# A change to a kernel

A Trainium2 kernel in raw Bass. Each change is traced through the code before it is run; then its result is given, and at the end why.

## The inputs

From the reference program:

~~~python
kernel_name = 'mk_xattn_ffn_d2_seqx_r8_625b05'
~~~

The reference program's inputs, by name, type and shape:

~~~text
x: float32 [32, 64, 256]
ctx_2048: float32 [32, 64, 256]
mask_BxS2_bk0: bool [32, 64]
L0_xattn_W_q: float32 [64, 64]
L0_xattn_W_k: float32 [64, 64]
L0_xattn_W_v: float32 [64, 64]
L0_xattn_W_o: float32 [64, 64]
L0_ffn_gate_w: float32 [16, 256]
L0_ffn_w1: float32 [16, 176, 256]
L0_ffn_b1: float32 [16, 176]
L0_ffn_w2: float32 [16, 256, 176]
L0_ffn_b2: float32 [16, 256]
L0_ffn_w3: float32 [16, 176, 256]
L0_ffn_b3: float32 [16, 176]
L0_ffn_sw1: float32 [352, 256]
L0_ffn_sb1: float32 [352]
L0_ffn_sw2: float32 [256, 352]
L0_ffn_sb2: float32 [256]
L0_ffn_sw3: float32 [352, 256]
L0_ffn_sb3: float32 [352]
L1_ffn_gate_w: float32 [256, 32]
L1_ffn_wg: float32 [32, 256, 96]
L1_ffn_wu: float32 [32, 256, 96]
L1_ffn_wd: float32 [32, 96, 256]
L1_ffn_sg: float32 [256, 192]
L1_ffn_su: float32 [256, 192]
L1_ffn_sd: float32 [192, 256]
~~~

## The kernel

This version passes the check below. Parts that the changes do not touch are left out, as marked.

~~~python
import concourse.bass as bass
from concourse import mybir
from contextlib import ExitStack
F32 = mybir.dt.float32
BF16 = mybir.dt.bfloat16
U32 = mybir.dt.uint32
I32 = mybir.dt.int32
U8 = mybir.dt.uint8
ALU = mybir.AluOpType
ACT = mybir.ActivationFunctionType
AX_X = mybir.AxisListType.X
P = 128
B, S, D = 32, 64, 256
TOKENS = B * S
NT = TOKENS // P
DC = D // P
HEADS, HD = 8, 32
# ... lines 18 to 20 left out
WEIGHT = D + 1
ROW = D + 2
LIST = TOKENS + P
RING = 8
# ... lines 25 to 27 left out
        self.n, self.experts, self.top, self.f, self.fchunk = n, experts, top, f, fchunk
        self.bias = bias
        self.shared, self.fs = shared, fs
# ... lines 31 to 41 left out
def exists(tile, count):
    return not isinstance(tile, int) or 0 <= tile < count
def wait_reuse(eng, sem, tile, lag, each=1):
    if not isinstance(tile, int) or tile - lag >= 0:
        eng.wait_ge(sem, (tile - lag + 1) * each)
def hold(eng, m):
    eng.sem_inc(m.s_held, 1)
def pipeline(eng, step, tiles, unroll, lead, lag, load=None):
# ... lines 50 to 80 left out
def program(nc, a, out):
    ctx = ExitStack()
    with ctx:
        def sb(name, shape, dt=F32):
            return ctx.enter_context(nc.sbuf_tensor(name, shape, dt))
        def sem(name):
            return nc.alloc_semaphore(name)
# ... lines 88 to 93 left out
        m.wq, m.wk, m.wv, m.wo = (m.w_att[:, i, :] for i in range(4))
# ... lines 95 to 101 stand in the diff
        m.upper = sb("upper", [P, P], BF16)
# ... lines 103 to 111 left out
        m.bank = [ctx.enter_context(nc.psum_tensor(f"bank{i}", [P, 512], F32)) for i in range(6)]
# ... lines 113 to 115 left out
        m.sem_weights = [sem("loaded_moe0"), sem("loaded_moe1")]
# ... lines 117 to 143 left out
    ctx = ExitStack()
    with ctx:
        def sem(name):
            return m.phase.take(name)
# ... lines 148 to 212 left out
Q, H = 0, 1
class Norms:
    def __init__(self, nc, ctx, m, name, h_lag):
        sb = lambda n, shape: ctx.enter_context(nc.sbuf_tensor(f"{name}_{n}", [P, 2] + shape, F32))
        sem = lambda n: m.phase.take(f"{name}_{n}")
# ... lines 218 to 223 left out
        self.s_out = [sem("normed_q"), sem("normed_h")]
    def tile(self, u, j, side):
        return tile_of(u, j, 1 if side == Q else -self.h_lag)[0:2]
    def sides(self, u, j):
        return [side for side in (Q, H) if exists(self.tile(u, j, side)[0], NT)]
def norm_stats(nc, dve, m, n, u, j, side, x):
    hold(dve, m)
    nc.vector.bn_stats(n.stats[:, j % 2, side, :], x).then_inc(n.s_stats[side], 1)
def norm_mean(nc, dve, m, n, u, j):
    for side in n.sides(u, j):
# ... lines 234 to 237 left out
    for side in n.sides(u, j):
# ... lines 239 to 241 left out
def norm_rstd(nc, pool, m, n, u, j):
    i = u * 2 + j
    if not n.sides(u, j):
        return
    for side in n.sides(u, j):
        wait_reuse(pool, n.s_out[side], n.tile(u, j, side)[0], 2)
    pool.wait_ge(n.s_var, i + 2)
    nc.gpsimd.tensor_tensor(n.rstd[:, j % 2, :], n.var[:, j % 2, :], m.mhalf[:, :], ALU.pow).then_inc(n.s_rstd, 1)
def norm_shift(nc, dve, m, n, u, j):
    if n.sides(u, j):
# ... lines 252 to 262 stand in the diff
    return m.x[:, bass.ds(t, 1), :].rearrange("p o n -> p (o n)")
class Router:
    def __init__(self, nc, ctx, m, l, bank):
        e, k = l.experts, l.top
        name = f"route{l.n}"
        sb = lambda n, shape, dt=F32: ctx.enter_context(nc.sbuf_tensor(f"{name}_{n}", [P, 2] + shape, dt))
        sem = lambda n: m.phase.take(f"{name}_{n}")
        self.l, self.bank = l, bank
        self.logits_ps = bank[:, 256:256 + e]
# ... lines 272 to 276 left out
        self.lg, self.top, self.negm = sb("logits", [e]), sb("top8", [8]), sb("neg_max", [1])
# ... lines 278 to 288 left out
        self.s_hT_ps, self.s_hT_sb, self.s_logits, self.s_lg, self.s_top, self.s_negm = sem("hT_ps"), sem("hT_sb"), sem("logits"), sem("lg"), sem("top"), sem("negm")
        self.s_idx, self.s_oh, self.s_sel, self.s_cum, self.s_rank, self.s_place = sem("idx"), sem("oh"), sem("sel"), sem("cum"), sem("rank"), sem("place")
        self.s_prod, self.s_slot, self.s_exps, self.s_w1, self.s_w2, self.s_w3 = sem("prod"), sem("slot"), sem("exps"), sem("w1"), sem("w2"), sem("w3")
        self.s_w4, self.s_weights, self.s_cwprod, self.s_cw, self.s_rows, self.s_dest = sem("w4"), sem("weights"), sem("cwprod"), sem("cw"), sem("rows"), sem("dest")
        self.s_sent = [sem("sent_even"), sem("sent_odd")]
        self.s_cwT_ps, self.s_cwT = sem("weightsT_ps"), sem("weightsT_sb")
# ... lines 295 to 297 left out
        self.ends, self.le, self.step, self.ls = tb("ends", [P, e]), tb("le", [P, e]), tb("step", [P, e]), tb("le_step", [P, e])
        self.onesf = tb("ones", [P, e])
        self.col = tb("col", [P, 4])
def first_small(eng, m, t):
    if isinstance(t, int) and t == 0:
        eng.wait_ge(m.sem_small, m.small_count)
def router_pe_transpose(nc, pe, m, r, h, s_h, t, b):
    pe.wait_ge(s_h, t + 1)
    wait_reuse(pe, r.s_hT_sb, t, 1)
# ... lines 307 to 313 stand in the diff
def router_act_hT(nc, act, m, r, s_gu, t, b):
    act.wait_ge(r.s_hT_ps, t + 1)
    wait_reuse(act, s_gu, t, 2)
    nc.scalar.activation(r.hT[:, b, :, :], r.bank[:, 0:D].rearrange("p (c n) -> p c n", c=DC), ACT.Copy).then_inc(r.s_hT_sb, 1)
def router_pe_logits(nc, pe, m, r, t, b):
    pe.wait_ge(r.s_hT_sb, t + 1)
    for c in range(DC):
        last = nc.tensor.matmul(r.logits_ps, r.hT[:, b, c, :], m.gate[r.l.n][:, c, :], start=(c == 0), stop=(c == DC - 1))
    last.then_inc(r.s_logits, 1)
def router_dve_top(nc, dve, m, r, t, b):
    v = nc.vector
    dve.wait_ge(r.s_logits, t + 1)
    wait_reuse(dve, r.s_exps, t, 2)
    v.tensor_copy(r.lg[:, b, :], r.logits_ps).then_inc(r.s_lg, 1)
    dve.wait_ge(r.s_lg, t + 1)
    hold(dve, m)
    v.max(r.top[:, b, :], r.lg[:, b, :]).then_inc(r.s_top, 1)
def router_dve_index(nc, dve, m, r, t, b):
    v = nc.vector
    dve.wait_ge(r.s_top, t + 1)
    hold(dve, m)
    v.max_index(r.idx[:, b, :], r.top[:, b, :], r.lg[:, b, :]).then_inc(r.s_idx, 1)
    v.tensor_scalar(r.negm[:, b, :], r.top[:, b, 0:1], -1.0, None, ALU.mult).then_inc(r.s_negm, 1)
def router_dve_onehot(nc, dve, m, r, t, b):
    l = r.l
    dve.wait_ge(r.s_idx, t + 1)
    nc.vector.tensor_tensor(r.oh[:, b, :, :], m.iota_e[l.n][:, :, :], r.idx[:, b, 0:l.top].unsqueeze(2).to_broadcast([P, l.top, l.experts]),
                            ALU.is_equal).then_inc(r.s_oh, 1)
def router_dve_chosen(nc, dve, m, r, t, b):
    dve.wait_ge(r.s_oh, t + 1)
    with nc.allow_low_precision("sums of ones"):
        nc.vector.tensor_reduce(r.sel[:, b, :], r.oh[:, b, :, :].rearrange("p k e -> p e k"), AX_X, ALU.add).then_inc(r.s_sel, 1)
def router_act_exps(nc, act, m, r, t, b):
# ... lines 347 to 349 left out
    if l.n == 0:
        nc.scalar.activation(r.ex[:, b, :], r.lg[:, b, :], ACT.Exp, bias=r.negm[:, b, :], accum_out=r.sum[:, b, :])
        nc.scalar.activation(r.ew[:, b, :], r.top[:, b, 0:l.top], ACT.Exp, bias=r.negm[:, b, :]).then_inc(r.s_exps, 1)
    else:
        nc.scalar.activation(r.ew[:, b, :], r.top[:, b, 0:l.top], ACT.Exp, scale=-1.0).then_inc(r.s_exps, 1)
def router_pe_rank(nc, pe, m, r, t, b):
    pe.wait_ge(r.s_sel, t + 1)
    pe.wait_ge(r.s_cum, t + 1)
    nc.tensor.matmul(r.rank_ps, m.upper[:, :], r.sel[:, b, :], start=True, stop=False)
    nc.tensor.matmul(r.rank_ps, m.ones[:, :], r.cum[:, :], start=False, stop=True).then_inc(r.s_rank, 1)
def router_dve_place(nc, dve, m, r, t, b, u):
# ... lines 361 to 366 stand in the diff
    dve.wait_ge(r.s_place, t + 1)
    v.tensor_tensor(r.prod[:, b, :, :], r.oh[:, b, :, :], r.place[:, b, :].unsqueeze(1).to_broadcast([P, k, e]), ALU.mult).then_inc(r.s_prod, 1)
# ... lines 369 to 371 left out
    else:
        v.tensor_scalar(r.wt[:, b, :], r.ew[:, b, :], 1.0, None, ALU.add).then_inc(r.s_w1, 1)
    dve.wait_ge(r.s_prod, t + 1)
    if not isinstance(t, int) or t >= 2:
# ... lines 376 to 400 left out
def router_act_rows(nc, act, m, r, h, t, b, u):
    k = r.l.top
    if not isinstance(t, int) or t >= 2:
        act.wait_ge(r.s_sent[b], u * (16 * k))
    nc.scalar.activation(r.pay[:, b, :, 0:D], h[:, b, :].unsqueeze(1).to_broadcast([P, k, D]), ACT.Copy).then_inc(r.s_rows, 1)
# ... lines 406 to 414 left out
def router_pe_weights(nc, pe, m, r, t, b):
    pe.wait_ge(r.s_cw, t + 1)
    wait_reuse(pe, r.s_cwT, t, 1)
    nc.tensor.matmul(r.cwT_ps, r.cw[:, b, :], m.ident[:, :], start=True, stop=True).then_inc(r.s_cwT_ps, 1)
def router_act_weights(nc, act, m, r, s_z, t, b):
    act.wait_ge(r.s_cwT_ps, t + 1)
    wait_reuse(act, s_z, t, 2)
    nc.scalar.activation(r.cwT[:, b, :], r.cwT_ps, ACT.Copy).then_inc(r.s_cwT, 1)
# ... lines 423 to 428 left out
        last = nc.tensor.matmul(r.bank[0:1, n * P:(n + 1) * P], r.col[:, n:n + 1], m.ident[:, :], start=True, stop=True)
    last.then_inc(r.s_rows_ps, 1)
TABLE_STEPS = 11
def router_dve_tables(nc, dve, m, r):
# ... lines 433 to 460 left out
    v.scalar_tensor_tensor(m.tab[:, 1, parts], r.tf[0:1, :], float(P), m.list0[l.n][0:1, :], ALU.mult, ALU.add).then_inc(r.s_tables, 1)
    dve.wait_ge(r.s_tables, 1)
def tile_of(u, j, by, unroll=2):
    uu, jj = shifted(u, j, by, unroll)
    return uu * unroll + jj, jj, uu
class Shared:
    def __init__(self, nc, ctx, m, l):
        name = f"shared{l.n}"
# ... lines 469 to 480 stand in the diff
            for d in range(DC):
                last = nc.tensor.matmul(bank[0:fs, c * P:(c + 1) * P], m.sw_in[s.l.n][:, d, half * s.l.fs + f0:half * s.l.fs + f0 + fs], r.hT[:, b, d, :],
                                        start=(d == 0), stop=(d == DC - 1))
# ... lines 484 to 505 stand in the diff
    for half in range(2):
        cols = slice(half * P, half * P + P)
        if l.bias:
            nc.tensor.matmul(s.out[:, half, :], r.cwT[:, b, :], m.b2[:, cols], start=True, stop=False)
        for c, (f0, fs) in enumerate(l.shared):
            last = nc.tensor.matmul(s.out[:, half, :], s.hid[0:fs, b, c, :], m.sw_out[l.n][0:fs, c, cols],
                                    start=(c == 0 and not l.bias), stop=(c == s.chunks - 1))
    last.then_inc(s.s_z, 1)
def shared_dve_add(nc, dve, m, s, t):
    dve.wait_ge(s.s_z, t + 1)
    tokens = token_rows(m, t).rearrange("p (h n) -> p h n", h=2)
    nc.vector.tensor_tensor(tokens, s.out, tokens, ALU.add).then_inc(s.s_x, 1)
def attend_heads(nc, m, a):
    l = LAYERS[0]
    ctx = ExitStack()
    with ctx:
        def sb(name, shape, dt=F32):
            return ctx.enter_context(nc.sbuf_tensor(name, shape, dt))
        def sem(name):
            return m.phase.take(name)
# ... lines 526 to 532 stand in the diff
        kB = sb("kB", [P, 2, DC, 2, HC, S])
# ... lines 534 to 536 left out
        on, z = sb("attended", [P, 2, D]), sb("q_less_attended", [P, 2, D])
# ... lines 538 to 544 stand in the diff
        s_pT, s_pT_sb, s_o, s_rec, s_on, s_z = sem("probsT_ps"), sem("probsT_sb"), sem("attended_ps"), sem("recip_done"), sem("attended_sb"), sem("z_done")
        s_y, s_x1 = sem("y_ps"), sem("x1_done")
        BH = P // HC
        with nc.Block() as block:
            @block.tensor
            def _(pe):
                mm = nc.tensor.matmul
                def project_qk(t, b, u):
                    pe.wait_ge(s_ctx[b], u * 16 + 16)
                    pe.wait_ge(n.s_out[Q], t + 1)
                    wait_reuse(pe, s_q_sb, t, 1)
                    wait_reuse(pe, s_k_sb, t, 1)
                    for c in range(DC):
                        mm(q_ps[:, c * P:(c + 1) * P], n.out[Q][:, b, c * P:(c + 1) * P], m.wq, start=True, stop=True)
                        last = mm(k_ps[:, c * P:(c + 1) * P], ctxt[:, b, c * P:(c + 1) * P], m.wk, start=True, stop=True)
# ... lines 560 to 566 stand in the diff
                    pe.wait_ge(s_k_sb, t + 1)
                    wait_reuse(pe, s_sub, t, 1)
                    for batch in range(2):
                        for c in range(DC):
                            last = mm(s_ps[64 * batch:64 * batch + 64, c * 256:(c + 1) * 256], qT[:, b, c, batch, :],
                                      kB[:, b, c, batch, :, :], start=True, stop=True)
                    last.then_inc(s_sc, 1)
                def turn_probs(t, b):
                    pe.wait_ge(s_exp, t + 1)
                    wait_reuse(pe, s_pT_sb, t, 1)
                    for g in range(4):
                        last = nc.tensor.transpose(pT_ps[:, g * P:(g + 1) * P], pr[:, b, g * P:(g + 1) * P], m.ident[:, :])
                    last.then_inc(s_pT, 1)
                def attend(t, b):
                    pe.wait_ge(s_pT_sb, t + 1)
                    pe.wait_ge(s_v_sb, t + 1)
                    wait_reuse(pe, s_on, t, 1, 2)
                    w = 2 * HD + 2
                    for batch in range(2):
                        for g in range(4):
                            last = mm(o_ps[64 * batch:64 * batch + 64, g * w:(g + 1) * w],
                                      pT[:, b, g * P + 64 * batch:g * P + 64 * batch + 64], vB[:, b, batch, g, :], start=True, stop=True)
                    last.then_inc(s_o, 1)
# ... lines 590 to 629 stand in the diff
                copy = lambda o, i: nc.scalar.activation(o, i, ACT.Copy)
                def keep_qk(t, b):
                    act.wait_ge(s_qk, t + 1)
                    wait_reuse(act, s_sc, t, 2)
                    copy(qT[:, b, :, :, :], q_ps[:, 0:D].rearrange("p (c a s) -> p c a s", c=DC, a=2)).then_inc(s_q_sb, 1)
                    for h in range(HC):
                        rows = slice(BH * h, BH * h + BH)
                        last = copy(kB[rows, b, :, :, h, :], k_ps[rows, 0:D].rearrange("p (c a s) -> p c a s", c=DC, a=2))
                    last.then_inc(s_k_sb, 1)
                def keep_probsT(t, b):
                    act.wait_ge(s_pT, t + 1)
                    wait_reuse(act, s_o, t, 2)
                    copy(pT[:, b, :], pT_ps[:, :]).then_inc(s_pT_sb, 1)
                def exps(t, b):
# ... lines 644 to 675 stand in the diff
                    pool.wait_ge(s_on, 2 * t + 2)
                    wait_reuse(pool, s_y, t, 2)
# ... lines 678 to 690 stand in the diff
            def _(dve):
                v = nc.vector
                def keep_v(t, b):
                    dve.wait_ge(s_v, t + 1)
                    wait_reuse(dve, s_o, t, 2)
                    for batch in range(2):
                        for par in range(2):
                            src = v_ps[64 * batch:64 * batch + 64, :].rearrange("p (g h n) -> p g h n", g=4, h=2)[:, :, par, :]
                            last = v.tensor_copy(vB[64 * par:64 * par + 64, b, batch, :, HD * par:HD * par + HD], src)
# ... lines 700 to 710 left out
                def recip_sums(t, b):
                    dve.wait_ge(s_o, t + 1)
                    v.reciprocal(rec[:, b, :].rearrange("p (g h) -> p g h", g=4), attended[:, :, 2 * HD:w]).then_inc(s_rec, 1)
                def divide(t, b, par):
                    dve.wait_ge(s_rec, t + 1)
                    wait_reuse(dve, s_z, t, 2)
                    v.tensor_tensor(on[:, b, :].rearrange("p (g h n) -> p g h n", g=4, h=2)[:, :, par, :], attended[:, :, HD * par:HD * par + HD],
                                    rec[:, b, :].rearrange("p (g h) -> p g h", g=4)[:, :, par:par + 1].to_broadcast([P, 4, HD]), ALU.mult).then_inc(s_on, 1)
                def residual(t):
                    dve.wait_ge(s_y, t + 1)
                    v.tensor_tensor(token_rows(m, t), y_ps[:, 0:D], token_rows(m, t), ALU.add).then_inc(s_x1, 1)
                def step(u, j):
# ... lines 723 to 766 stand in the diff
                dve.wait_ge(s_init, 2)
                for par in range(2):
                    last = v.memset(vB[64 * par:64 * par + 64, :, :, :, 2 * HD + par:2 * HD + par + 1], 1.0)
                last.then_inc(s_init, 1)
# ... lines 771 to 777 stand in the diff
                def load_tokens(t, b):
                    wait_reuse(sp, n.s_stats[Q], t, 2)
# ... lines 780 to 783 left out
                def step(u, j):
                    t0, b0, _u = tile_of(u, j, 2)
# ... lines 786 to 793 left out
def experts(nc, m, l):
    ctx = ExitStack()
    with ctx:
        def sb(name, shape, dt=F32):
            return ctx.enter_context(nc.sbuf_tensor(f"moe{l.n}_{name}", shape, dt))
        def sem(name):
            return m.phase.take(f"moe{l.n}_{name}")
# ... lines 801 to 805 left out
        gu, sil, hid = sb("gate_up", [P, 2, 2 * f]), sb("silu", [P, 2, f]), sb("hidden", [P, 2, f])
        s_in, s_out = [sem(f"rows_in{i}") for i in range(RING)], [sem(f"rows_out{i}") for i in range(RING)]
        s_xT_ps, s_xT, s_gu_ps, s_gu = sem("rowsT_ps"), sem("rowsT_sb"), sem("gate_up_ps"), sem("gate_up_sb")
        s_sil, s_hid, s_hT_ps, s_hT, s_y_ps, s_y = sem("silu_done"), sem("hidden_done"), sem("hiddenT_ps"), sem("hiddenT_sb"), sem("y_ps"), sem("y_done")
        s_tail = sem("tails_zeroed")
        with nc.Block() as block:
# ... lines 812 to 950 left out
            def _(pool):
# ... lines 952 to 960 left out
                for k in range(RING):
                    pool.wait_ge(s_out[k], 16 * (n // RING))
def attend_masked(nc, m, a):
    l0, l = LAYERS
    ctx = ExitStack()
    with ctx:
        def sb(name, shape, dt=F32):
            return ctx.enter_context(nc.sbuf_tensor("masked_" + name, shape, dt))
# ... lines 969 to 975 stand in the diff
        qT, kT, pT = sb("qT", [P, 2, D]), sb("kT", [P, 2, D]), sb("probsT", [P, 2, P])
# ... lines 977 to 984 left out
        s_qT, s_qT_sb, s_kT_sb, s_sc, s_sm, s_filled, s_max, s_exp = (
            sem("qT_ps"), sem("qT_sb"), sem("kT_sb"), sem("scores_ps"), sem("scores_sb"), sem("scores_filled"), sem("row_max"), sem("probs_done"))
        s_rec, s_valid, s_pT, s_pT_sb, s_o, s_x = sem("recip_done"), sem("scale_done"), sem("probsT_ps"), sem("probsT_sb"), sem("out_ps"), sem("x_done")
        with nc.Block() as block:
# ... lines 989 to 1012 left out
            def _(pe):
# ... lines 1014 to 1033 left out
                def turn_probs(t, b):
                    pe.wait_ge(s_exp, t + 1)
                    wait_reuse(pe, s_pT_sb, t, 1)
                    nc.tensor.transpose(pT_ps[:, 0:P], pr[:, b, :], m.ident[:, :]).then_inc(s_pT, 1)
                def attend(t, b, u):
                    pe.wait_ge(s_val[b], u * 16 + 16)
                    pe.wait_ge(s_pT_sb, t + 1)
                    wait_reuse(pe, s_x, t, 1)
# ... lines 1042 to 1068 stand in the diff
                copy = lambda o, i: nc.scalar.activation(o, i, ACT.Copy)
                def keep_qT(t, b):
                    act.wait_ge(s_qT, t + 1)
                    wait_reuse(act, s_sc, t, 2)
                    copy(qT[:, b, :], qT_ps[:, 0:D]).then_inc(s_qT_sb, 1)
                def exps(t, b):
# ... lines 1075 to 1077 left out
                    for batch in range(2):
                        rows = slice(64 * batch, 64 * batch + 64)
                        last = nc.scalar.activation(pr[rows, b, 64 * batch:64 * batch + 64], sm[rows, b, :], ACT.Exp,
                                                    bias=negmax[rows, b, :], accum_out=sums[rows, b, :])
                    last.then_inc(s_exp, 1)
                def keep_pT(t, b):
# ... lines 1084 to 1122 stand in the diff
            def _(dve):
                v = nc.vector
                def add_results(t, b, u):
                    dve.wait_ge(s_res[b], u * 16 + 16)
                    v.tensor_tensor(token_rows(m, t), token_rows(m, t), res[:, b, 0:D], ALU.add).then_inc(s_add, 1)
                    dve.wait_ge(s_add, t + 1)
                    v.tensor_tensor(token_rows(m, t), token_rows(m, t), res[:, b, D:2 * D], ALU.add).then_inc(s_sum, 1)
# ... lines 1130 to 1133 left out
                def mask_scores(t, b):
                    dve.wait_ge(s_sc, t + 1)
                    wait_reuse(dve, s_exp, t, 2)
                    v.scalar_tensor_tensor(sm[:, b, :], s_ps[:, 0:S], float(D) ** -0.5, keep[:, bass.ds(t, 1), :].rearrange("p o s -> p (o s)"),
                                           ALU.mult, ALU.mult).then_inc(s_sm, 1)
                    dve.wait_ge(s_sm, t + 1)
# ... lines 1140 to 1188 stand in the diff
                dve.wait_ge(s_mask, 1)
                v.tensor_scalar(fill[:, :, :], keep[:, :, :], -1.0, 1e30, ALU.add, ALU.mult)
# ... lines 1191 to 1197 stand in the diff
    ctx = ExitStack()
    with ctx:
        def sem(name):
            return m.phase.take("finish_" + name)
        res = ctx.enter_context(nc.sbuf_tensor("finish_results", [P, 2, l.top * D], F32))
        part = ctx.enter_context(nc.sbuf_tensor("finish_sums", [P, 2, 3 * D], F32))
        s_res = [sem("results_even"), sem("results_odd")]
        s_a, s_b, s_c, s_d = sem("six_to_three"), sem("three_to_two"), sem("two_to_one"), sem("summed")
        s_out = sem("stored")
# ... lines 1207 to 1271 left out
~~~

## The check

Each version is built for the chip and then run in the instruction-level simulator with its race detector on. The run must end, and the outputs must be finite and agree with the reference within bounds. A version can fail by a data race, a semaphore race, a deadlock, NaN or inf, wrong values, a read of memory that it has not written, or a refusal by the build. The simulator fills memory that was never written with NaN and refuses most reads of bytes that still belong to an earlier tile.

## Change 1, to the kernel above

~~~diff
--- before.py
+++ after.py
@@ -95,7 +95,7 @@
         m.gate = [sb("gate0", [P, DC, 16]), sb("gate1", [P, DC, 32])]
         m.sw_in = [sb("sw_in0", [P, DC, 704]), sb("sw_in1", [P, DC, 384])]
         m.sw_out = [sb("sw_out0", [P, 3, D]), sb("sw_out1", [96, 2, D])]
-        m.sbias = sb("sbias", [P, 3, 2])
+        m.sbias = sb("sbias", [P, 3, 3])
         m.b2 = sb("b2", [17, D])
         m.mask8 = sb("mask8", [P, NT, S], U8)
         m.ident = sb("ident", [P, P])
@@ -252,11 +252,12 @@
         dve.wait_ge(n.s_rstd, u * 2 + j + 2)
         nc.vector.scalar_tensor_tensor(n.shift[:, j % 2, :], n.mv[:, j % 2, :, 0], -1.0, n.rstd[:, j % 2, :],
                                        ALU.mult, ALU.mult).then_inc(n.s_shift, 1)
-def norm_apply(nc, act, n, u, j, side, x, readers):
+def norm_apply(nc, act, m, n, u, j, side, x, readers):
     t, b = n.tile(u, j, side)
     act.wait_ge(n.s_shift, u * 2 + j + 2)
     for sem in readers:
         wait_reuse(act, sem, t, 2)
+    hold(act, m)
     nc.scalar.activation(n.out[side][:, b, :], x, ACT.Identity, bias=n.shift[:, j % 2, side:side + 1],
                          scale=n.rstd[:, j % 2, side:side + 1]).then_inc(n.s_out[side], 1)
 def token_rows(m, t):
@@ -307,7 +308,7 @@
     wait_reuse(pe, r.s_lg, t, 1)
     wait_reuse(pe, r.s_place, t, 1)
     if r.l.bias:
-        wait_reuse(pe, r.s_cwT, t, 1)
+        wait_reuse(pe, r.s_cwT, t, 2)
     for c in range(DC):
         last = nc.tensor.transpose(r.bank[:, c * P:(c + 1) * P], h[:, b, c * P:(c + 1) * P], m.ident[:, :])
     last.then_inc(r.s_hT_ps, 1)
@@ -361,6 +362,8 @@
     v, l = nc.vector, r.l
     e, k = l.experts, l.top
     dve.wait_ge(r.s_rank, t + 1)
+    if l.bias:
+        wait_reuse(dve, r.s_cwT, t, 1)
     v.tensor_tensor(r.place[:, b, :], r.rank_ps, m.list0[l.n][:, :], ALU.add).then_inc(r.s_place, 1)
     with nc.allow_low_precision("counts up to the number of tiles"):
         v.tensor_tensor(r.cum[:, :], r.cum[:, :], r.sel[:, b, :], ALU.add).then_inc(r.s_cum, 1)
@@ -469,12 +472,17 @@
         sem = lambda n: m.phase.take(f"{name}_{n}")
         self.l, self.chunks = l, len(l.shared)
         self.gates, self.ups, self.out = m.pair[:, 0, :], m.pair[:, 1, :], m.pair[:, :, 3 * P:4 * P]
-        self.act = ctx.enter_context(nc.sbuf_tensor(f"{name}_silu", [P, 2, self.chunks, P], F32))
+        self.act = ctx.enter_context(nc.sbuf_tensor(f"{name}_tanh", [P, 2, self.chunks, P], F32))
         self.hid = ctx.enter_context(nc.sbuf_tensor(f"{name}_hidden", [P, 2, self.chunks, P], F32))
-        self.s_gu, self.s_act, self.s_hid, self.s_z, self.s_x = sem("gate_up_ps"), sem("silu_done"), sem("hidden_done"), sem("out_ps"), sem("added")
-        self.groups = [slice(c, c + 1) for c in range(self.chunks)] if l.bias else [slice(0, self.chunks)]
+        self.s_gu, self.s_act, self.s_hid, self.s_z, self.s_x = sem("gate_up_ps"), sem("tanh_done"), sem("hidden_done"), sem("out_ps"), sem("added")
+        self.s_one, self.s_silu = sem("tanh_and_one"), sem("silu_done")
+        self.groups = self.chunks if l.bias else 1
+        if l.bias:
+            self.biased = ctx.enter_context(nc.sbuf_tensor(f"{name}_gates", [P, 2, self.chunks, P], F32))
+    def places(self, bank):
+        return bank[0:self.l.shared[0][1], 0:self.chunks * P].rearrange("p (c n) -> p c n", c=self.chunks)
 def shared_pe_in(nc, pe, m, s, r, t, b):
-    wait_reuse(pe, s.s_hid, t, 1, len(s.groups))
+    wait_reuse(pe, s.s_hid, t, 1, s.groups)
     wait_reuse(pe, s.s_x, t, 1)
     for c, (f0, fs) in enumerate(s.l.shared):
         for half, bank in ((0, s.gates), (1, s.ups)):
@@ -484,22 +492,38 @@
     last.then_inc(s.s_gu, 1)
 def shared_act(nc, act, m, s, t, b):
     act.wait_ge(s.s_gu, t + 1)
-    wait_reuse(act, s.s_hid, t, 2, len(s.groups))
-    for g in s.groups:
-        fs = s.l.shared[g.start][1]
-        bias = m.sbias[0:fs, g.start, 0:1] if s.l.bias else 0.0
-        nc.scalar.activation(s.act[0:fs, b, g, :].rearrange("p c n -> p (c n)"), s.gates[0:fs, g.start * P:g.stop * P], ACT.Silu, bias=bias).then_inc(s.s_act, 1)
+    wait_reuse(act, s.s_hid, t, 2, s.groups)
+    if s.l.bias:
+        for c, (f0, fs) in enumerate(s.l.shared):
+            gate = s.gates[0:fs, c * P:(c + 1) * P]
+            nc.scalar.activation(s.act[0:fs, b, c, :], gate, ACT.Tanh, bias=m.sbias[0:fs, c, 2:3], scale=0.5)
+            last = nc.scalar.activation(s.biased[0:fs, b, c, :], gate, ACT.Identity, bias=m.sbias[0:fs, c, 0:1])
+        last.then_inc(s.s_act, 1)
+    else:
+        fs = s.l.shared[0][1]
+        nc.scalar.activation(s.act[0:fs, b, :, :], s.places(s.gates), ACT.Tanh, scale=0.5).then_inc(s.s_act, 1)
+def shared_pool_silu(nc, pool, m, s, t, b):
+    pool.wait_ge(s.s_act, t + 1)
+    hold(pool, m)
+    nc.gpsimd.tensor_scalar(s.act[:, b, :, :], s.act[:, b, :, :], 1.0, 0.0, ALU.add, ALU.add).then_inc(s.s_one, 1)
+    pool.wait_ge(s.s_one, t + 1)
+    nc.gpsimd.tensor_tensor(s.act[:, b, :, :], s.act[:, b, :, :], s.biased[:, b, :, :], ALU.mult).then_inc(s.s_silu, 1)
 def shared_dve_hidden(nc, dve, m, s, t, b):
     wait_reuse(dve, s.s_z, t, 2)
-    for n, g in enumerate(s.groups):
-        fs = s.l.shared[g.start][1]
-        dve.wait_ge(s.s_act, t * len(s.groups) + (n + 1))
-        bias = m.sbias[0:fs, g.start, 1:2] if s.l.bias else 0.0
-        nc.vector.scalar_tensor_tensor(s.hid[0:fs, b, g, :].rearrange("p c n -> p (c n)"), s.ups[0:fs, g.start * P:g.stop * P], bias,
-                                       s.act[0:fs, b, g, :].rearrange("p c n -> p (c n)"), ALU.add, ALU.mult).then_inc(s.s_hid, 1)
+    if s.l.bias:
+        dve.wait_ge(s.s_silu, t + 1)
+        for c, (f0, fs) in enumerate(s.l.shared):
+            nc.vector.scalar_tensor_tensor(s.hid[0:fs, b, c, :], s.ups[0:fs, c * P:(c + 1) * P], m.sbias[0:fs, c, 1:2],
+                                           s.act[0:fs, b, c, :], ALU.add, ALU.mult).then_inc(s.s_hid, 1)
+    else:
+        fs = s.l.shared[0][1]
+        dve.wait_ge(s.s_act, t + 1)
+        nc.vector.scalar_tensor_tensor(s.act[0:fs, b, :, :], s.act[0:fs, b, :, :], 1.0, s.places(s.gates), ALU.add, ALU.mult).then_inc(s.s_silu, 1)
+        dve.wait_ge(s.s_silu, t + 1)
+        nc.vector.tensor_tensor(s.hid[0:fs, b, :, :], s.act[0:fs, b, :, :], s.places(s.ups), ALU.mult).then_inc(s.s_hid, 1)
 def shared_pe_out(nc, pe, m, s, r, t, b):
     l = s.l
-    pe.wait_ge(s.s_hid, (t + 1) * len(s.groups))
+    pe.wait_ge(s.s_hid, (t + 1) * s.groups)
     wait_reuse(pe, s.s_x, t, 1)
     if l.bias:
         pe.wait_ge(r.s_cwT, t + 1)
@@ -526,7 +550,7 @@
         q_ps, k_ps = m.bank[0][:, 0:D], m.bank[0][:, D:2 * D]
         v_ps, y_ps = m.bank[1][:, 0:D], m.bank[1][:, D:2 * D]
         s_ps, pT_ps, o_ps, h_ps = m.bank[2:6]
-        n = Norms(nc, ctx, m, "norm0", 2)
+        n = Norms(nc, ctx, m, "norm0", 1)
         r = Router(nc, ctx, m, l, h_ps)
         sh = Shared(nc, ctx, m, l)
         qT = sb("qT", [P, 2, DC, 2, S])
@@ -538,7 +562,7 @@
         ctxt = sb("context", [P, 2, D])
         s_init = sem("att_zeroed")
         s_ctx, s_in = [sem("context_even"), sem("context_odd")], [sem("tokens_even"), sem("tokens_odd")]
-        s_bias = m.sem_weights[0]
+        s_bias, s_halved = m.sem_weights[0], sem("weights_halved")
         s_qk, s_v = sem("qk_ps"), sem("v_ps")
         s_q_sb, s_k_sb, s_v_sb = sem("q_sb"), sem("k_sb"), sem("v_sb")
         s_sc, s_max, s_sub, s_exp = sem("scores_ps"), sem("row_max"), sem("scores_less_max"), sem("probs_done")
@@ -560,7 +584,7 @@
                     last.then_inc(s_qk, 1)
                 def project_v(t, b):
                     wait_reuse(pe, s_v_sb, t, 1)
-                    wait_reuse(pe, s_x1, t, 2)
+                    wait_reuse(pe, s_x1, t, 1)
                     mm(v_ps, m.wv, ctxt[:, b, :], start=True, stop=True).then_inc(s_v, 1)
                 def scores(t, b):
                     pe.wait_ge(s_q_sb, t + 1)
@@ -590,40 +614,40 @@
                 def output(t, b):
                     pe.wait_ge(s_z, t + 1)
                     wait_reuse(pe, s_x1, t, 1)
-                    pe.wait_ge(s_v_sb, min(t + 2, NT) if isinstance(t, int) else t + 2)
+                    pe.wait_ge(s_v_sb, t + 1)
                     mm(y_ps[:, 0:D], m.wo, z[:, b, :], start=True, stop=True).then_inc(s_y, 1)
                 def step(u, j):
                     t, b, u0 = tile_of(u, j, 0)
                     t1, b1, _u = tile_of(u, j, -1)
                     t2, b2, _u = tile_of(u, j, -2)
                     t3, b3, _u = tile_of(u, j, -3)
-                    t4, b4, _u = tile_of(u, j, -4)
                     if exists(t2, NT):
-                        output(t2, b2)
+                        router_pe_rank(nc, pe, m, r, t2, b2)
                     if exists(t, NT):
                         project_qk(t, b, u0)
-                    if exists(t4, NT):
-                        router_pe_weights(nc, pe, m, r, t4, b4)
-                    if exists(t1, NT):
-                        turn_probs(t1, b1)
                     if exists(t3, NT):
-                        first_small(pe, m, t3)
-                        router_pe_transpose(nc, pe, m, r, n.out[H], n.s_out[H], t3, b3)
-                    if exists(t, NT):
-                        project_v(t, b)
-                    if exists(t4, NT):
-                        shared_pe_out(nc, pe, m, sh, r, t4, b4)
-                    if exists(t3, NT):
-                        router_pe_logits(nc, pe, m, r, t3, b3)
-                    if exists(t1, NT):
-                        attend(t1, b1)
+                        router_pe_weights(nc, pe, m, r, t3, b3)
+                    if exists(t1, NT):
+                        output(t1, b1)
                     if exists(t, NT):
                         scores(t, b)
                     if exists(t3, NT):
-                        router_pe_rank(nc, pe, m, r, t3, b3)
-                        shared_pe_in(nc, pe, m, sh, r, t3, b3)
+                        shared_pe_out(nc, pe, m, sh, r, t3, b3)
+                    if exists(t, NT):
+                        project_v(t, b)
+                    if exists(t1, NT):
+                        first_small(pe, m, t1)
+                        router_pe_transpose(nc, pe, m, r, n.out[H], n.s_out[H], t1, b1)
+                    if exists(t, NT):
+                        turn_probs(t, b)
+                    if exists(t1, NT):
+                        router_pe_logits(nc, pe, m, r, t1, b1)
+                    if exists(t, NT):
+                        attend(t, b)
+                    if exists(t2, NT):
+                        shared_pe_in(nc, pe, m, sh, r, t2, b2)
                 pe.wait_ge(s_init, 3)
-                pipeline(pe, step, NT, 2, 0, 4)
+                pipeline(pe, step, NT, 2, 0, 3)
                 router_pe_tables(nc, pe, m, r)
             @block.scalar
             def _(act):
@@ -644,32 +668,35 @@
                     act.wait_ge(s_sub, t + 1)
                     wait_reuse(act, s_pT, t, 2)
                     nc.scalar.activation(pr[:, b, :], sm[:, b, :], ACT.Exp, scale=float(HD) ** -0.5).then_inc(s_exp, 1)
+                def apply(u, j, side, readers):
+                    if side in n.sides(u, j):
+                        norm_apply(nc, act, m, n, u, j, side, token_rows(m, n.tile(u, j, side)[0]), readers)
                 def step(u, j):
                     t, b, _u = tile_of(u, j, 0)
                     t1, b1, _u = tile_of(u, j, -1)
-                    t3, b3, u3 = tile_of(u, j, -3)
-                    t4, b4, _u = tile_of(u, j, -4)
+                    t2, b2, u2 = tile_of(u, j, -2)
+                    t3, b3, _u = tile_of(u, j, -3)
                     if exists(t, NT):
                         keep_qk(t, b)
-                    if exists(t4, NT):
-                        router_act_weights(nc, act, m, r, sh.s_z, t4, b4)
-                    if exists(t1, NT):
-                        keep_probsT(t1, b1)
                     if exists(t3, NT):
-                        first_small(act, m, t3)
-                        router_act_hT(nc, act, m, r, sh.s_gu, t3, b3)
-                    for side, readers in ((Q, [s_qk, s_z]), (H, [r.s_hT_ps, r.s_rows])):
-                        if side in n.sides(u, j):
-                            norm_apply(nc, act, n, u, j, side, token_rows(m, n.tile(u, j, side)[0]), readers)
-                    if exists(t3, NT):
-                        router_act_exps(nc, act, m, r, t3, b3)
-                        router_act_rows(nc, act, m, r, n.out[H], t3, b3, u3)
+                        router_act_weights(nc, act, m, r, sh.s_z, t3, b3)
+                        if isinstance(t3, int) and t3 == 0:
+                            act.wait_ge(s_halved, 1)
+                        shared_act(nc, act, m, sh, t3, b3)
+                    if exists(t2, NT):
+                        router_act_exps(nc, act, m, r, t2, b2)
+                        router_act_rows(nc, act, m, r, n.out[H], t2, b2, u2)
+                    apply(u, j, H, [r.s_hT_ps, r.s_rows])
                     if exists(t, NT):
                         exps(t, b)
-                    if exists(t3, NT):
-                        shared_act(nc, act, m, sh, t3, b3)
+                    if exists(t1, NT):
+                        first_small(act, m, t1)
+                        router_act_hT(nc, act, m, r, sh.s_gu, t1, b1)
+                    apply(u, j, Q, [s_qk, s_z])
+                    if exists(t, NT):
+                        keep_probsT(t, b)
                 act.wait_ge(s_init, 3)
-                pipeline(act, step, NT, 2, 1, 4)
+                pipeline(act, step, NT, 2, 1, 3)
             @block.gpsimd
             def _(pool):
                 def subtract(t, b):
@@ -678,13 +705,15 @@
                     nc.gpsimd.tensor_tensor(z[:, b, :], n.out[Q][:, b, :], on[:, b, :], ALU.subtract).then_inc(s_z, 1)
                 def step(u, j):
                     t1, b1, _u = tile_of(u, j, -1)
-                    t4, b4, _u = tile_of(u, j, -4)
-                    if exists(t4, NT):
-                        router_pool_send(nc, pool, m, r, t4, b4, range(l.top))
+                    t3, b3, _u = tile_of(u, j, -3)
+                    if exists(t1, NT):
+                        subtract(t1, b1)
+                    if exists(t3, NT):
+                        shared_pool_silu(nc, pool, m, sh, t3, b3)
                     norm_rstd(nc, pool, m, n, u, j)
-                    if exists(t1, NT):
-                        subtract(t1, b1)
-                pipeline(pool, step, NT, 2, 1, 4)
+                    if exists(t3, NT):
+                        router_pool_send(nc, pool, m, r, t3, b3, range(l.top))
+                pipeline(pool, step, NT, 2, 1, 3)
                 for b in range(2):
                     pool.wait_ge(r.s_sent[b], 16 * l.top * NT // 2)
             @block.vector
@@ -723,44 +752,48 @@
                     t0, b0, u0 = tile_of(u, j, 1)
                     t, b, _u = tile_of(u, j, 0)
                     t1, b1, _u = tile_of(u, j, -1)
-                    t2, b2, _u = tile_of(u, j, -2)
-                    t3, b3, u3 = tile_of(u, j, -3)
-                    t4, b4, _u = tile_of(u, j, -4)
+                    t2, b2, u2 = tile_of(u, j, -2)
+                    t3, b3, _u = tile_of(u, j, -3)
+                    if exists(t1, NT):
+                        recip_sums(t1, b1)
+                        divide(t1, b1, 0)
+                        divide(t1, b1, 1)
                     if exists(t2, NT):
-                        residual(t2)
+                        router_dve_place(nc, dve, m, r, t2, b2, u2)
+                    if exists(t1, NT):
+                        residual(t1)
                     if exists(t0, NT):
                         dve.wait_ge(s_in[b0], u0 * 16 + 16)
                         norm_stats(nc, dve, m, n, u, j, Q, token_rows(m, t0))
-                    if exists(t2, NT):
-                        dve.wait_ge(s_x1, t2 + 1)
-                        norm_stats(nc, dve, m, n, u, j, H, token_rows(m, t2))
+                    if exists(t1, NT):
+                        dve.wait_ge(s_x1, t1 + 1)
+                        norm_stats(nc, dve, m, n, u, j, H, token_rows(m, t1))
                     norm_mean(nc, dve, m, n, u, j)
                     norm_var(nc, dve, m, n, u, j)
-                    if exists(t, NT):
-                        keep_v(t, b)
+                    if exists(t3, NT):
+                        shared_dve_hidden(nc, dve, m, sh, t3, b3)
                     norm_shift(nc, dve, m, n, u, j)
-                    if exists(t3, NT):
-                        first_small(dve, m, t3)
-                        router_dve_top(nc, dve, m, r, t3, b3)
-                    if exists(t4, NT):
-                        shared_dve_add(nc, dve, m, sh, t4)
-                    if exists(t1, NT):
-                        recip_sums(t1, b1)
-                    if exists(t3, NT):
-                        router_dve_index(nc, dve, m, r, t3, b3)
-                    if exists(t1, NT):
-                        divide(t1, b1, 0)
-                    if exists(t3, NT):
-                        router_dve_onehot(nc, dve, m, r, t3, b3)
-                    if exists(t1, NT):
-                        divide(t1, b1, 1)
-                    if exists(t3, NT):
-                        router_dve_chosen(nc, dve, m, r, t3, b3)
                     if exists(t, NT):
                         scores_less_max(t, b)
                     if exists(t3, NT):
-                        router_dve_place(nc, dve, m, r, t3, b3, u3)
-                        shared_dve_hidden(nc, dve, m, sh, t3, b3)
+                        shared_dve_add(nc, dve, m, sh, t3)
+                    if exists(t, NT):
+                        keep_v(t, b)
+                    if exists(t1, NT):
+                        first_small(dve, m, t1)
+                        if isinstance(t1, int) and t1 == 0:
+                            halve()
+                        router_dve_top(nc, dve, m, r, t1, b1)
+                        router_dve_index(nc, dve, m, r, t1, b1)
+                        router_dve_onehot(nc, dve, m, r, t1, b1)
+                        router_dve_chosen(nc, dve, m, r, t1, b1)
+                def halve():
+                    for c, (f0, fs) in enumerate(l.shared):
+                        v.tensor_scalar(m.sbias[0:fs, c, 2:3], m.sbias[0:fs, c, 0:1], 0.5, None, ALU.mult)
+                        v.tensor_scalar(m.sw_out[0][0:fs, c, :], m.sw_out[0][0:fs, c, :], 0.5, None, ALU.mult)
+                    v.tensor_scalar(m.sw_out[1][:, :, :], m.sw_out[1][:, :, :], 0.5, None, ALU.mult).then_inc(s_halved, 1)
+                v.memset(sh.act[:, :, :, :], 0.0)
+                v.memset(sh.biased[:, :, :, :], 0.0)
                 v.memset(n.mv[:, :, :, :], 1.0)
                 for op in (v.memset(kB[:, :, :, :, :, :], 0.0), v.memset(vB[:, :, :, :, :], 0.0)):
                     op.then_inc(s_init, 1)
@@ -771,7 +804,7 @@
                 dve.wait_ge(s_init, 3)
                 v.memset(r.cw[:, :, 16:17], 1.0)
                 v.memset(r.cum[:, :], 0.0).then_inc(r.s_cum, 1)
-                pipeline(dve, step, NT, 2, 1, 4)
+                pipeline(dve, step, NT, 2, 1, 3)
                 router_dve_tables(nc, dve, m, r)
             @block.sync
             def _(sp):
@@ -969,7 +1002,7 @@
         def sem(name):
             return m.phase.take("masked_" + name)
         qT_ps, kT_ps, s_ps, pT_ps, o_ps, h_ps = m.bank
-        n = Norms(nc, ctx, m, "norm1", 1)
+        n = Norms(nc, ctx, m, "norm1", 0)
         r = Router(nc, ctx, m, l, h_ps)
         sh = Shared(nc, ctx, m, l)
         res = sb("results", [P, 2, l0.top * D])
@@ -1042,27 +1075,28 @@
                     mm(o_ps[:, 0:D], pT[:, b, :], val[:, b, :], start=True, stop=True).then_inc(s_o, 1)
                 def step(u, j):
                     t, b, u0 = tile_of(u, j, 0)
-                    t1, b1, u1 = tile_of(u, j, -1)
+                    t1, b1, _u = tile_of(u, j, -1)
                     t2, b2, _u = tile_of(u, j, -2)
-                    t3, b3, _u = tile_of(u, j, -3)
                     if exists(t, NT):
                         turn(t, b, u0)
                     if exists(t1, NT):
-                        turn_probs(t1, b1)
+                        router_pe_transpose(nc, pe, m, r, n.out[H], n.s_out[H], t1, b1)
                     if exists(t2, NT):
-                        router_pe_transpose(nc, pe, m, r, n.out[H], n.s_out[H], t2, b2)
-                    if exists(t3, NT):
-                        shared_pe_out(nc, pe, m, sh, r, t3, b3)
+                        shared_pe_out(nc, pe, m, sh, r, t2, b2)
                     if exists(t, NT):
                         scores(t, b)
                     if exists(t1, NT):
-                        attend(t1, b1, u1)
-                    if exists(t2, NT):
-                        router_pe_logits(nc, pe, m, r, t2, b2)
-                        router_pe_rank(nc, pe, m, r, t2, b2)
-                        shared_pe_in(nc, pe, m, sh, r, t2, b2)
+                        router_pe_logits(nc, pe, m, r, t1, b1)
+                    if exists(t, NT):
+                        turn_probs(t, b)
+                    if exists(t1, NT):
+                        router_pe_rank(nc, pe, m, r, t1, b1)
+                    if exists(t, NT):
+                        attend(t, b, u0)
+                    if exists(t1, NT):
+                        shared_pe_in(nc, pe, m, sh, r, t1, b1)
                 pe.wait_ge(s_init, 1)
-                pipeline(pe, step, NT, 2, 0, 3)
+                pipeline(pe, step, NT, 2, 0, 2)
                 router_pe_tables(nc, pe, m, r)
             @block.scalar
             def _(act):
@@ -1084,39 +1118,38 @@
                     act.wait_ge(s_pT, t + 1)
                     wait_reuse(act, s_o, t, 2)
                     copy(pT[:, b, :], pT_ps[:, 0:P]).then_inc(s_pT_sb, 1)
+                def apply(u, j, side, readers):
+                    if side in n.sides(u, j):
+                        norm_apply(nc, act, m, n, u, j, side, token_rows(m, n.tile(u, j, side)[0]), readers)
                 def step(u, j):
                     t, b, _u = tile_of(u, j, 0)
-                    t1, b1, _u = tile_of(u, j, -1)
-                    t2, b2, u2 = tile_of(u, j, -2)
+                    t1, b1, u1 = tile_of(u, j, -1)
                     if exists(t, NT):
                         keep_qT(t, b)
                     if exists(t1, NT):
-                        keep_pT(t1, b1)
-                    if exists(t2, NT):
-                        router_act_hT(nc, act, m, r, sh.s_gu, t2, b2)
+                        router_act_hT(nc, act, m, r, sh.s_gu, t1, b1)
                     if exists(t, NT):
                         exps(t, b)
-                    if exists(t2, NT):
-                        router_act_exps(nc, act, m, r, t2, b2)
-                    for side, readers in ((Q, [s_qT]), (H, [r.s_hT_ps, r.s_rows])):
-                        if side in n.sides(u, j):
-                            norm_apply(nc, act, n, u, j, side, token_rows(m, n.tile(u, j, side)[0]), readers)
-                    if exists(t2, NT):
-                        router_act_rows(nc, act, m, r, n.out[H], t2, b2, u2)
-                        shared_act(nc, act, m, sh, t2, b2)
+                        keep_pT(t, b)
+                    if exists(t1, NT):
+                        router_act_exps(nc, act, m, r, t1, b1)
+                        router_act_rows(nc, act, m, r, n.out[H], t1, b1, u1)
+                        shared_act(nc, act, m, sh, t1, b1)
+                    apply(u, j, H, [r.s_hT_ps, r.s_rows])
+                    apply(u, j, Q, [s_qT])
                 act.wait_ge(s_init, 1)
-                pipeline(act, step, NT, 2, 1, 2)
+                pipeline(act, step, NT, 2, 1, 1)
             @block.gpsimd
             def _(pool):
                 def step(u, j):
-                    t3, b3, _u = tile_of(u, j, -3)
+                    t2, b2, _u = tile_of(u, j, -2)
                     half = l.top // 2
-                    if exists(t3, NT):
-                        router_pool_send(nc, pool, m, r, t3, b3, range(half))
+                    if exists(t2, NT):
+                        router_pool_send(nc, pool, m, r, t2, b2, range(half))
                     norm_rstd(nc, pool, m, n, u, j)
-                    if exists(t3, NT):
-                        router_pool_send(nc, pool, m, r, t3, b3, range(half, l.top))
-                pipeline(pool, step, NT, 2, 1, 3)
+                    if exists(t2, NT):
+                        router_pool_send(nc, pool, m, r, t2, b2, range(half, l.top))
+                pipeline(pool, step, NT, 2, 1, 2)
                 for b in range(2):
                     pool.wait_ge(r.s_sent[b], 16 * l.top * NT // 2)
             @block.vector
@@ -1140,49 +1173,49 @@
                     v.tensor_tensor(sm[:, b, :], sm[:, b, :], fill[:, bass.ds(t, 1), :].rearrange("p o s -> p (o s)"), ALU.add).then_inc(s_filled, 1)
                     dve.wait_ge(s_filled, t + 1)
                     v.tensor_reduce(negmax[:, b, :], sm[:, b, :], AX_X, ALU.max, negate=True).then_inc(s_max, 1)
-                def residual(t, b):
+                def recip_sums(t, b):
                     dve.wait_ge(s_exp, t + 1)
                     v.reciprocal(rec[:, b, :], sums[:, b, :]).then_inc(s_rec, 1)
                     dve.wait_ge(s_rec, t + 1)
                     v.tensor_tensor(rec[:, b, :], rec[:, b, :], valid[:, bass.ds(t, 1)], ALU.mult).then_inc(s_valid, 1)
+                def residual(t, b):
                     dve.wait_ge(s_valid, t + 1)
                     dve.wait_ge(s_o, t + 1)
                     v.scalar_tensor_tensor(token_rows(m, t), o_ps[:, 0:D], rec[:, b, :], token_rows(m, t), ALU.mult, ALU.add).then_inc(s_x, 1)
                 def step(u, j):
                     t0, b0, u0 = tile_of(u, j, 1)
                     t, b, _u = tile_of(u, j, 0)
-                    t1, b1, _u = tile_of(u, j, -1)
-                    t2, b2, u2 = tile_of(u, j, -2)
-                    t3, b3, _u = tile_of(u, j, -3)
-                    if exists(t3, NT):
-                        shared_dve_hidden(nc, dve, m, sh, t3, b3)
+                    t1, b1, u1 = tile_of(u, j, -1)
+                    t2, b2, _u = tile_of(u, j, -2)
                     if exists(t, NT):
                         keep_kT(t, b)
+                    if exists(t2, NT):
+                        shared_dve_add(nc, dve, m, sh, t2)
+                    if exists(t, NT):
+                        mask_scores(t, b)
+                    if exists(t1, NT):
+                        router_dve_top(nc, dve, m, r, t1, b1)
+                        router_dve_index(nc, dve, m, r, t1, b1)
+                        router_dve_onehot(nc, dve, m, r, t1, b1)
+                        router_dve_chosen(nc, dve, m, r, t1, b1)
                     if exists(t0, NT):
                         add_results(t0, b0, u0)
                     if exists(t, NT):
-                        mask_scores(t, b)
-                    if exists(t1, NT):
-                        residual(t1, b1)
+                        recip_sums(t, b)
                     if exists(t0, NT):
                         dve.wait_ge(s_sum, t0 + 1)
                         norm_stats(nc, dve, m, n, u, j, Q, token_rows(m, t0))
-                    if exists(t1, NT):
-                        dve.wait_ge(s_x, t1 + 1)
-                        norm_stats(nc, dve, m, n, u, j, H, token_rows(m, t1))
+                    if exists(t, NT):
+                        residual(t, b)
+                        dve.wait_ge(s_x, t + 1)
+                        norm_stats(nc, dve, m, n, u, j, H, token_rows(m, t))
                     norm_mean(nc, dve, m, n, u, j)
                     norm_var(nc, dve, m, n, u, j)
-                    if exists(t2, NT):
-                        router_dve_top(nc, dve, m, r, t2, b2)
-                    if exists(t3, NT):
-                        shared_dve_add(nc, dve, m, sh, t3)
-                    if exists(t2, NT):
-                        router_dve_index(nc, dve, m, r, t2, b2)
+                    if exists(t1, NT):
+                        router_dve_place(nc, dve, m, r, t1, b1, u1)
                     norm_shift(nc, dve, m, n, u, j)
-                    if exists(t2, NT):
-                        router_dve_onehot(nc, dve, m, r, t2, b2)
-                        router_dve_chosen(nc, dve, m, r, t2, b2)
-                        router_dve_place(nc, dve, m, r, t2, b2, u2)
+                    if exists(t1, NT):
+                        shared_dve_hidden(nc, dve, m, sh, t1, b1)
                 v.memset(n.mv[:, :, :, :], 1.0)
                 v.memset(pr[:, :, :], 0.0).then_inc(s_init, 1)
                 v.tensor_scalar(keep[:, :, :], m.mask8[:, :, :], 1.0, None, ALU.mult).then_inc(s_mask, 1)
@@ -1191,7 +1224,7 @@
                 v.tensor_reduce(valid[:, :], keep[:, :, :], AX_X, ALU.max).then_inc(s_mask, 1)
                 dve.wait_ge(s_mask, 2)
                 v.memset(r.cum[:, :], 0.0).then_inc(r.s_cum, 1)
-                pipeline(dve, step, NT, 2, 1, 3)
+                pipeline(dve, step, NT, 2, 1, 2)
                 router_dve_tables(nc, dve, m, r)
 def finish(nc, m, out):
     l = LAYERS[1]
~~~

### Trace

1. Hunks in order.
- `m.sbias` grows to `[P, 3, 3]`.
- `norm_apply` gains `m` and a `hold(act, m)`.
- The transpose's `s_cwT` wait goes from lag 1 to lag 2, and `router_dve_place` gains `wait_reuse(dve, r.s_cwT, t, 1)`.
- `Shared` moves from Silu to Tanh, with new `s_one`, `s_silu`, `biased`, integer `groups`, and a Pool step `shared_pool_silu`.
- attend_heads: `h_lag` 2 to 1, new `s_halved`, `project_v` waits `s_x1` at lag 1, `output` waits `s_v_sb` at t+1. PE, ACT, Pool and DVE are reordered, depth 4 becomes 3, and `halve()` is added.
- attend_masked: `h_lag` 1 to 0, depth 3 becomes 2, `residual` is split.

2. Is the arithmetic right? Silu(g) = g·0.5·(tanh(g/2)+1). Layer 0: ACT writes tanh(0.5·gate + `sbias[...,2]`) with column 2 = 0.5·column 0, and `biased` = gate + bias. Pool forms (tanh+1)·biased, and DVE multiplies by (up + bias). Layer 1: (act+1)·gates, then ·ups. The missing 0.5 sits in `m.sw_out[0]` and `m.sw_out[1]`, each multiplied once because `halve()` runs only for static t1 == 0. `m.b2` enters through a separate matmul and must stay unscaled, which it does. Values agree.

3. Who writes the new bytes before the first read? `halve()` follows `first_small(dve, m, t1)`. Its last op increments `s_halved`, after the earlier DVE ops of the same queue. ACT waits `s_halved` at t3 == 0 before reading `sbias[...,2:3]`. PE reads `sw_out[0]` in `shared_pe_out` after `s_hid`, which follows that ACT work. `sw_out[1]` is read in a later phase. The load lines for `sbias` and `sw_out` are left out, so whether `sem_small` covers them and how the `sbias` load slices cannot be checked.

4. Pool reads all 128 partitions of `s.act` and `s.biased`, while ACT writes only `0:fs`. Are the remaining rows written? `v.memset(sh.act...)` and `v.memset(sh.biased...)` stand before the memsets that feed `s_init`, and ACT waits `s_init` 3 before anything that raises `s_act`. Unused rows give (0+1)·0 = 0 on every trip, hence finite. Pool's second op waits `s_one`, so its read of its own output is ordered.

5. Reuse of `act`/`biased` slot b: tile t waits `s_hid` for t-2 times `groups`. In layer 0 that is `chunks` increments per tile from DVE, and `s_hid` follows `s_silu`, so both Pool ops have finished. `s_act` now rises once per tile, matching `t + 1` in Pool and in the DVE else-branch. The PE count `(t + 1) * s.groups` matches: layer 1 has one increment on the last product only.

6. Bank 1 holds `v_ps` and `y_ps`. PE step i: `output(t1)` writes y after `s_v_sb` >= t1+1, so `keep_v(t-1)` has finished reading. `project_v(t)` waits `s_x1` >= t, so `residual(t-1)` has read y. The next `output(t)` waits for `keep_v(t)`. At t=0 neither reuse wait exists and nothing was written. No collision.

7. Bank 5 is the suspicious one. PE now issues `router_pe_rank(t2)` and later `router_pe_weights(t3)`. `s_cw` >= t3+1 was met a step ago, so PE can write `cwT_ps` while DVE would read `rank_ps` for t2. The PSUM rule forbids one bank × quadrant being accessed by two engines at once. Step 3: rank(1), weights(0). DVE's place(1) first waits `s_cwT` >= 1, meaning ACT has copied cwT(0) and therefore PE has completed that matmul. The added wait closes it. A middle step 8: place(6) waits `s_cwT` >= 6, i.e. tile 5 = t3. Last: step NT+2 has weights(NT-1) and no place, while place(NT-1) in the step before waited for cwT(NT-2).

8. The other side of the bank: `router_pe_transpose(t1)` waits `s_place` >= t1, which is tile t2, which in turn followed cwT(t3). Lag 2 on `s_cwT` is thus already implied. Could ACT still be reading cwT(t4) while PE writes rank(t2)? `s_sel` for t2 comes from DVE after place(t3), which waited for cwT(t4). Logits wait `s_hT_sb`, and rank waits `s_sel`, after the logits copy. Ordered.

9. Does the new wait make a cycle? DVE place(t2) needs ACT cwT(t3), which needs PE weights(t3), after rank(t2) and project_qk(t). project_qk(t) needs Q norm of t from ACT's previous step, and ACT's `keep_qk(t)` follows it. None of these needs this step's DVE place.

10. Rest of a layer 0 step. residual(t1) needs `s_y`, which needs `s_z`: Pool's subtract, first in its step, after both divides. Pool silu(t3) needs ACT `shared_act(t3)`, which needs `s_gu` from PE's previous step. DVE hidden(t3) follows, then norm_shift after Pool's rstd. PE `shared_pe_out(t3)` waits hidden(t3), then `project_v`. transpose(t1) needs ACT apply H, which needs that shift. turn_probs(t) needs exps(t), which needs scores_less_max(t), after norm_shift, on scores already issued. ACT then does hT(t1), PE logits, ACT keep_probsT(t), PE attend(t), whose `s_v_sb` comes from keep_v(t) before DVE top(t1). No cycle.

11. Pair banks, layer 0: `shared_pe_in(t2)` waits hid(t3) and `s_x`(t3). `shared_pe_out(t3)` waits all of hid(t3), after ACT read the gates and DVE the ups. `hT` slot: ACT hT(t1) waits `s_gu` of t1-2 = t3, issued a step earlier. Payload: rows(t2) waits `s_sent[b]` at u2·16k, tile t2-2, sent by Pool in the previous step.

12. Layer 1 step: mask_scores(t) needs scores(t). top(t1) needs logits(t1), issued next on PE, with hT(t1) early on ACT. recip_sums(t) needs exps(t). residual(t) needs attend(t), behind turn_probs and rank(t1), whose `s_sel` precedes. Then norm_var, place(t1), norm_shift via Pool. hidden(t1) needs ACT `shared_act(t1)`, which needs `shared_pe_in(t1)`, waiting hid(t2) of the previous step. ACT's apply H (tile t) and Q (t+1) follow. With `h_lag` 0 the last norm step is NT-1, inside lag 1. No cycle, and bank 5 stays guarded by `s_place` and `s_sel`.

13. Operands: Pool touches only SBUF. The DVE ops with `s.places(...)` have one PSUM input each, as the VectorE rule demands. Tanh shares the exp table set. `biased` adds 3 KiB per partition, and the total cannot be formed. `halve` is bound before `pipeline` calls `step`. The new `hold` calls only increment `s_held`; no printed line waits on it.

14. Weighing: no fault is found in the printed lines. The riskiest new access is PE's `cwT_ps` write beside DVE's `rank_ps` read in bank 5, closed by `wait_reuse(dve, r.s_cwT, t, 1)`. Remaining risk lies in the unseen loads, `pipeline` peeling and space. The forecast is a pass.

Verdict before the run: it passes the check (chance of passing: 80 in 100).

### Result

The version passed the check.

## Why change 1 passed

A near version deadlocked:

~~~text
DeadlockException: Deadlock detected!
simulate(): machine quiescent with 11 timeline(s) still parked — deadlock:
  Core 0: PE waits for ACT, ACT waits for PE.
  The program has branches, so an instruction said to be still to come may never run.
  Core 0: PE is stuck at I-251 (Matmult, kernel.py:313): route0_weightsT_sb (Sem141) is 0 and must be >= 1. ACT I-906 (Activation, kernel.py:425) would add 1, but comes 12 instructions after I-889, where ACT is stuck; 7 more instructions would add to it.
[cut]
~~~

From that version to this one:

~~~diff
--- before.py
+++ after.py
@@ -309,5 +309,5 @@
     wait_reuse(pe, r.s_place, t, 1)
     if r.l.bias:
-        wait_reuse(pe, r.s_cwT, t, 1)
+        wait_reuse(pe, r.s_cwT, t, 2)
     for c in range(DC):
         last = nc.tensor.transpose(r.bank[:, c * P:(c + 1) * P], h[:, b, c * P:(c + 1) * P], m.ident[:, :])
~~~

The riskiest line is the guard on the router bank in `router_pe_transpose`. In layer 0 the PE step calls it for t1 = t - 1, but `router_pe_weights`, whose result ACT copies to raise `s_cwT`, only for t3 = t - 3.

With lag 1, transpose(1) in step 2 needs `s_cwT` >= 1. The matmul for tile 0 is issued in step 3, later on the same in-order PE program, so that wait holds back its own source. The near run shows this: PE stands at a Matmult with `route0_weightsT_sb` at 0 and needing 1. ACT's I-906, which would add 1, comes 12 instructions after I-889, where ACT is stuck. Likely I-889 is the copy that waits for transpose(1) through `r.s_hT_ps`; the message does not name that pair.

With lag 2, transpose(1) has no such wait. Transpose(2) in step 3 needs 1, and weights(0) stands earlier in that step. Every later trip asks for t1 - 1 = t3 + 1, which is the current step's weights.

The looser lag does not expose the bank. Transpose(t1) also needs `s_place` >= t1, and place(t2) first passes `wait_reuse(dve, r.s_cwT, t, 1)`, so ACT has copied tile t3's weights. The deciding rule, a wait needs an increment not queued behind it, comes from the code and the message.

On a chip. No chip run of this version is shown, and a pass in the simulator leaves that open.

The trace in hindsight. The forecast was right. Steps 7 to 9 decided it: `s_place` and the new DVE wait order the bank, and the lag-2 wait is met by the current step's weights matmul. Step 8 shows lag 2 to be implied but does not try lag 1, the value that deadlocks at transpose(1). Step 3 rested on left-out load lines, step 7's timing of `s_cw` on left-out router lines, and step 14 on the unseen `pipeline`; for the simulator the pass settles these doubts and the space sum.

To carry over. When a software pipeline is shortened, recompute each reuse wait's lag from the step offsets of the waiting and producing calls on the same queue, and find the first trip on which the wait asks for an increment issued later.
